# A change to a kernel

A Trainium2 kernel in Tile for eight cores. Each change is traced through the code before it is run; then its result is given, and at the end why.

## The inputs

From the reference program:

~~~python
kernel_name = 'mk_seq_preln_d1_jaxref_r4_1f2186'
~~~

The reference program's inputs, by name, type and shape, before any split over the cores:

~~~text
L0_attn_x: bfloat16 [1, 4096, 512]
L0_attn_A_log: bfloat16 [512, 16]
L0_attn_D: bfloat16 [512]
L0_attn_x_proj_w: bfloat16 [160, 512]
L0_attn_dt_proj_w: bfloat16 [512, 128]
L0_attn_dt_proj_b: bfloat16 [512]
L0_ffn_router_logits: bfloat16 [512, 8]
L0_ffn_gating_einsum: bfloat16 [8, 2, 512, 512]
L0_ffn_linear: bfloat16 [8, 512, 512]
L0_ffn_per_expert_scale: bfloat16 [8]
L0_ffn_router_scale: bfloat16 [512]
~~~

## The kernel

This version passes the check below.

~~~python
import concourse.tile as tile
import concourse.bass as bass
from concourse import mybir
F32 = mybir.dt.float32
BF = mybir.dt.bfloat16
OP = mybir.AluOpType
AF = mybir.ActivationFunctionType
AX = mybir.AxisListType
ET = mybir.EngineType
G = [list(range(8))]
MESH = ("core_a", "core_b", "hbm")
CH = [128, 128, 128, 128]
NC = len(CH)
BASE = [8 * sum(CH[:c]) for c in range(NC)]
def input_shard_spec():
    return {
        "L0_attn_A_log": (MESH, None),
        "L0_ffn_gating_einsum": (MESH, None, None, None),
    }
def kernel(tc, ins, outs):
    nc = tc.nc
    x = ins["L0_attn_x"]
    out = outs[0]
    pid = nc.sync.partition_id()
    dld = [nc.dram_tensor(f"dld{c}", [64, 8, n], F32) for c, n in enumerate(CH)]
    bcd = [nc.dram_tensor(f"bcd{c}", [32, 8, n], F32) for c, n in enumerate(CH)]
    rud = [nc.dram_tensor(f"rud{c}", [128, 8, n], BF) for c, n in enumerate(CH)]
    yrd = [nc.dram_tensor(f"yrd{c}", [n, 8, 64], F32) for c, n in enumerate(CH[:-1])]
    ogd = [nc.dram_tensor(f"ogd{c}", [n, 8, 512], BF) for c, n in enumerate(CH)]
    with tc.sbuf_pool(name="w", bufs=1) as W, tc.sbuf_pool(name="sc", bufs=2) as A:
        early_cm = tc.sbuf_pool(name="early", bufs=1)
        E = early_cm.__enter__()
        xb = W.tile([128, NC, 512], BF, name="xb")
        wx = E.tile([128, 512], BF, name="wx")
        wbc = E.tile([32, 512], BF, name="wbc")
        wdt = E.tile([128, 4, 128], BF, name="wdt")
        bt = W.tile([8, 2, 64], BF, name="bt")
        gl = E.tile([128, 8, 512], BF, name="gl")
        dbc = W.tile([128, 512], BF, name="dbc")
        alog = E.tile([8, 128], BF, name="alog")
        rw = E.tile([128, 4, 8], BF, name="rw")
        rs = E.tile([4, 128], BF, name="rs")
        pes = W.tile([128, 8], BF, name="pes")
        def ldx(c):
            n = CH[c]
            nc.sync.dma_start(out=xb[0:n, c, :], in_=x[0, bass.ds(pid * n + BASE[c], n), :])
        nc.scalar.dma_start(out=wx[:], in_=ins["L0_attn_x_proj_w"][0:128, :])
        nc.scalar.dma_start(out=wdt[:], in_=ins["L0_attn_dt_proj_w"].rearrange("(a p) r -> p a r", p=128))
        ldx(0)
        nc.sync.dma_start(out=wbc[:], in_=ins["L0_attn_x_proj_w"][128:160, :])
        for k in range(2):
            nc.sync.dma_start(out=bt[:, k, :], in_=ins["L0_attn_dt_proj_b"].rearrange("(s d) -> s d", s=8))
        nc.sync.dma_start(out=gl[:], in_=ins["L0_ffn_gating_einsum"][0].rearrange("g (a p) f -> p (g a) f", p=128))
        nc.sync.dma_start(out=alog[:], in_=ins["L0_attn_A_log"].rearrange("(j d) n -> j (d n)", j=8))
        nc.sync.dma_start(out=dbc[:], in_=ins["L0_attn_D"][:].partition_broadcast(128))
        for c in range(1, NC):
            ldx(c)
        nc.sync.dma_start(out=rw[:], in_=ins["L0_ffn_router_logits"].rearrange("(a p) e -> p a e", p=128))
        nc.sync.dma_start(out=rs[:], in_=ins["L0_ffn_router_scale"].rearrange("(a p) -> a p", p=128))
        nc.sync.dma_start(out=pes[:], in_=ins["L0_ffn_per_expert_scale"][:].partition_broadcast(128))
        nhalf = W.tile([128, 1], F32, name="nhalf")
        idb = W.tile([128, 128], BF, name="idb")
        idf = W.tile([128, 128], F32, name="idf")
        seld = W.tile([128, 8, 128], BF, name="seld")
        idd = W.tile([128, 2, 128], BF, name="idd")
        sel32 = W.tile([128, 4, 32], F32, name="sel32")
        nc.vector.memset(nhalf[:], -0.5)
        kw = dict(allow_small_or_imprecise_dtypes=True)
        it = E.tile([128, 128], F32, name="it")
        nc.gpsimd.iota(it[:], pattern=[[-1, 128]], base=0, channel_multiplier=1, **kw)
        nc.vector.tensor_scalar(idf[:], it[:], 0.0, None, OP.is_equal)
        nc.vector.tensor_copy(idb[:], idf[:])
        it2 = E.tile([128, 2, 2, 64], F32, name="it2")
        nc.gpsimd.iota(it2[:], pattern=[[-64, 2], [0, 2], [-1, 64]], base=0, channel_multiplier=1, **kw)
        nc.vector.tensor_scalar(idd[:], it2[:].rearrange("p a b c -> p a (b c)"), 0.0, None, OP.is_equal)
        def consts():
            t1 = E.tile([128, 1024], BF, name="t1")
            it3 = E.tile([128, 8, 8, 16], BF, name="it3")
            nc.gpsimd.iota(it3[:], pattern=[[-8, 8], [-1, 8], [0, 16]], base=0, channel_multiplier=1, **kw)
            i3 = it3[:].rearrange("p a b c -> p (a b c)")
            nc.vector.tensor_scalar(t1[:], i3, 0.0, None, OP.is_equal)
            nc.vector.scalar_tensor_tensor(seld[:].rearrange("p a b -> p (a b)"), i3, 64.0, t1[:], OP.is_equal, OP.add)
            it5 = E.tile([128, 4, 32], F32, name="it5")
            t2 = E.tile([128, 128], F32, name="t2")
            nc.gpsimd.iota(it5[:], pattern=[[128, 4], [-16, 32]], base=0, channel_multiplier=1, **kw)
            i5 = it5[:].rearrange("p a b -> p (a b)")
            nc.vector.tensor_scalar(t2[:], i5, 0.0, None, OP.is_ge)
            nc.vector.scalar_tensor_tensor(sel32[:].rearrange("p a b -> p (a b)"), i5, 15.0, t2[:], OP.is_le, OP.mult)
        wxT = W.tile([128, 4, 128], BF, name="wxT")
        wbcT = W.tile([128, 4, 32], BF, name="wbcT")
        wdtT = W.tile([128, 8, 2, 64], BF, name="wdtT")
        asc = W.tile([128, 8], F32, name="asc")
        rwf = W.tile([128, 4, 8], F32, name="rwf")
        wg = W.tile([128, 8, 4, 1024], BF, name="wg")
        hlast = W.tile([128, 8], F32, name="hlast")
        recu0 = A.tile([128, 8, CH[0]], BF, name="recu")
        yrl = W.tile([128, 8, 64], F32, name="yrl")
        shared = [d[:] for d in dld + bcd + rud + yrd + ogd] + [wg[:].rearrange("p r a h -> p (r a h)"), recu0[:].rearrange("p a b -> p (a b)"), yrl[:].rearrange("p a b -> p (a b)")]
        cc_cm = tc.collective(replica_groups=G, shared_outs=shared, sems=5 * NC + 4)
        cc = cc_cm.__enter__()
        sems = list(cc.sems)
        def exchange(dst, src, **kw):
            sem = sems.pop()
            inc = cc.remote_dma_broadcast_einops(dst, src, remote_sem=sem, **kw)
            cc.wait_inc(sem, inc, acquire=[dst])
        A2A = dict(rearrange="R P S F -> S P R F")
        AG = dict(repeat="R p f -> S p R f")
        with tc.psum_pool(name="qps", bufs=1) as Q:
            def bank(tag, shape, dt=F32):
                return Q.tile(shape, dt, name=tag, bufs=2 if tag == "gp" else 1)
            xds, recus, BCs = {}, {}, {}
            def prologue(c):
                n = CH[c]
                st = A.tile([128, 6], F32, name="st")
                mv = A.tile([128, 2], F32, name="mv")
                rstd = A.tile([128, 1], F32, name="rstd")
                xc = xb[0:n, c, :]
                nc.vector.bn_stats(st[0:n], xc)
                nc.vector.bn_aggr(mv[0:n], st[0:n])
                nc.vector.tensor_scalar(rstd[0:n], mv[0:n, 1:2], 1e-5, None, OP.add)
                nc.gpsimd.tensor_tensor(rstd[0:n], rstd[0:n], nhalf[0:n], OP.pow)
                yield 1
                u = A.tile([128, 512], F32, name="u", bufs=1)
                uh = A.tile([128, 512], BF, name="uh", bufs=1)
                ul = A.tile([128, 512], BF, name="ul", bufs=1)
                nc.vector.tensor_scalar(u[0:n], xc, mv[0:n, 0:1], rstd[0:n], OP.subtract, OP.mult)
                nc.scalar.copy(uh[0:n], u[0:n])
                yield 1
                nc.vector.tensor_sub(ul[0:n], u[0:n], uh[0:n])
                uT = A.tile([128, 4, 2, n], BF, name="uT", bufs=1)
                for k, src in enumerate((uh, ul)):
                    tp = bank(("tk", "gp")[c == 0], [128, 4, n], BF)
                    for a in range(4):
                        nc.tensor.transpose(tp[:, a, :], src[0:n, a * 128:(a + 1) * 128], idb[0:n, 0:n])
                    nc.scalar.copy(uT[:, :, k, :], tp[:])
                    if k == 0:
                        yield 1
                xd = A.tile([128, 512], F32, name="xd")
                nc.gpsimd.tensor_mul(xd[0:n], u[0:n], dbc[0:n])
                nc.gpsimd.tensor_add(xd[0:n], xd[0:n], xc)
                xds[c] = xd
                yield 1
                def proj(dst, w):
                    for k in range(2):
                        for a in range(4):
                            nc.tensor.matmul(dst[:], w[:, a, :], uT[:, a, k, :], start=(a + k == 0), stop=(a + k == 4))
                ps_r = bank(("tk", "gp")[c == 0], [128, n])
                proj(ps_r, wxT)
                drh = A.tile([128, n], BF, name="drh", bufs=1)
                drl = A.tile([128, n], BF, name="drl", bufs=1)
                nc.scalar.copy(drh[:], ps_r[:])
                nc.vector.tensor_sub(drl[:], ps_r[:], drh[:])
                ps_b = bank(("tk", "gp")[c == 0], [32, n])
                proj(ps_b, wbcT)
                paybc = A.tile([32, n], F32, name="paybc", bufs=1)
                nc.scalar.copy(paybc[:], ps_b[:])
                exchange(bcd[c][:], paybc[:], **AG)
                yield "exp"
                sp = A.tile([128, 8, n], F32, name="sp", bufs=1)
                payu = A.tile([128, 8, n], BF, name="payu", bufs=1)
                for hf in range(2):
                    ps = bank(("tk", "gp")[c == 0], [128, 4, n])
                    for i in range(4):
                        s = 4 * hf + i
                        nc.tensor.matmul(ps[:, i, :], bt[:].rearrange("p a b -> p (a b)"), idb[0:8, s:s + 1].broadcast_to([8, n]), start=True, stop=False)
                        lw = wdtT[:, s].rearrange("p a b -> p (a b)")
                        nc.tensor.matmul(ps[:, i, :], lw, drh[:], start=False, stop=False)
                        nc.tensor.matmul(ps[:, i, :], lw, drl[:], start=False, stop=True)
                    nc.scalar.activation(sp[:, 4 * hf:4 * hf + 4, :], ps[:], AF.Softplus)
                yield 1
                for hf in range(2):
                    pu = bank(("tk", "gp")[c == 0], [128, 4, n])
                    for i in range(4):
                        s = 4 * hf + i
                        for k in range(2):
                            nc.tensor.matmul(pu[:, i, :], idd[:, s % 2, :], uT[:, s // 2, k, :], start=(k == 0), stop=(k == 1))
                    sl = slice(4 * hf, 4 * hf + 4)
                    nc.vector.tensor_mul(payu[0:64, sl, :], sp[0:64, sl, :], pu[0:64])
                    nc.vector.tensor_mul(sp[64:128, sl, :], sp[64:128, sl, :], pu[64:128])
                    nc.scalar.copy(payu[64:128, sl, :], sp[64:128, sl, :])
                    if hf == 0:
                        exchange(dld[c][:], sp[0:64], **A2A)
                yield 1
                for hf in range(2):
                    sl = slice(4 * hf, 4 * hf + 4)
                    nc.vector.tensor_sub(payu[64:128, sl, :], sp[64:128, sl, :], payu[64:128, sl, :])
                if c == 0:
                    exchange(recu0[:], payu[:], **A2A)
                else:
                    exchange(rud[c][:], payu[:], **A2A)
                yield 4
                ldbc(c)
            def ldbc(c):
                T = 8 * CH[c]
                r = []
                if c == 0:
                    recus[c] = recu0
                else:
                    recus[c] = A.tile([128, 8, CH[c]], BF, name="recu")
                    nc.sync.dma_start(out=recus[c][:], in_=rud[c][:])
                for k in range(2):
                    t = A.tile([128, T], F32, name="Bq" if k == 0 else "Cq")
                    nc.sync.dma_start(out=t[:], in_=bcd[c][16 * k:16 * k + 16].rearrange("p r t -> p (r t)").unsqueeze(0).broadcast_to([8, 16, T]))
                    r.append(t)
                BCs[c] = r
            def wprep():
                tp = bank("gp", [128, 4, 128], BF)
                for a in range(4):
                    nc.tensor.transpose(tp[:, a, :], wx[:, a * 128:(a + 1) * 128], idb[:])
                nc.scalar.copy(wxT[:], tp[:])
                tp = bank("gp", [128, 4, 128], BF)
                for a in range(4):
                    nc.tensor.transpose(tp[:, a, :], wdt[:, a, :], idb[:])
                for k in range(2):
                    nc.vector.tensor_copy(wdtT[:, :, k, :], tp[:].rearrange("p a (s d) -> p (a s) d", s=2))
                tp = bank("up", [128, 4, 32], BF)
                for a in range(4):
                    nc.tensor.transpose(tp[:, a, :], wbc[:, a * 128:(a + 1) * 128], idb[0:32, 0:32])
                nc.scalar.copy(wbcT[:], tp[:])
            def wprep2():
                sm = bank("up", [128, 64], BF)
                nc.tensor.transpose(sm[:, 0:8], alog[:], idb[0:8, 0:8])
                nc.tensor.transpose(sm[:, 32:36], rs[:], idb[0:4, 0:4])
                nc.scalar.activation(asc[:], sm[:, 0:8], AF.Exp)
                nc.vector.tensor_scalar(asc[:], asc[:], -1.0, None, OP.mult)
                rsT = E.tile([128, 4], F32, name="rsT")
                nc.vector.tensor_scalar(rsT[:], sm[:, 32:36], float(512.0 ** -0.5), None, OP.mult)
                for a in range(4):
                    nc.vector.tensor_scalar(rwf[:, a, :], rw[:, a, :], rsT[:, a:a + 1], None, OP.mult)
            wgT = E.tile([128, 4, 1024], BF, name="wgT")
            def wgate(a):
                tpu = Q.tile([128, 2, 512], BF, name="du")
                for m in range(8):
                    nc.tensor.transpose(tpu[:, m // 4, (m % 4) * 128:(m % 4 + 1) * 128], gl[:, m, a * 128:(a + 1) * 128], idb[:])
                nc.vector.tensor_copy(wgT[:, a, :], tpu[:].rearrange("p a b -> p (a b)"))
            def wsend(a):
                exchange(wg[:, :, a, :], wgT[:, a, :], **AG)
            steps = [(c, j) for c in range(NC) for j in range(8)]
            X, Y, DU, yps, yrs = {}, {}, {}, {}, {}
            def ld(s):
                if s >= len(steps):
                    return
                c, j = steps[s]
                T = 8 * CH[c]
                X[s] = A.tile([128, T], F32, name="X", bufs=5)
                nc.sync.dma_start(out=X[s][:], in_=dld[c][8 * j:8 * j + 8].rearrange("p r t -> p (r t)").unsqueeze(1).broadcast_to([8, 16, T]))
            def duB(s):
                if s >= len(steps):
                    return
                c, j = steps[s]
                n = CH[c]
                DU[s] = Q.tile([128, 8 * n], F32, name="du")
                for g in range(2):
                    nc.tensor.matmul(DU[s][:, g * 4 * n:(g + 1) * 4 * n], seld[:, j, :], recus[c][:, 4 * g:4 * g + 4, :], start=True, stop=True)
            def ex(s):
                if s >= len(steps):
                    return
                c, j = steps[s]
                nc.scalar.activation(X[s][:], X[s][:], AF.Exp, scale=asc[:, j:j + 1])
            def db(s):
                if s >= len(steps):
                    return
                c, j = steps[s]
                Y[s] = A.tile([128, 8 * CH[c]], F32, name="Y", bufs=3)
                nc.vector.tensor_mul(Y[s][:], DU[s][:], BCs[c][0][:])
            def sc(s):
                c, j = steps[s]
                T = 8 * CH[c]
                nc.vector.tensor_tensor_scan(Y[s][:], X[s][:], Y[s][:], 0.0 if c == 0 else hlast[:, j:j + 1], OP.mult, OP.add)
            def hl(s):
                if s < 0:
                    return
                c, j = steps[s]
                T = 8 * CH[c]
                if c < NC - 1:
                    nc.scalar.copy(hlast[:, j:j + 1], Y[s][:, T - 1:T])
            def pm(s):
                c, j = steps[s]
                nc.gpsimd.tensor_mul(X[s][:], Y[s][:], BCs[c][1][:])
            def ns(s):
                if s < 0:
                    return
                c, j = steps[s]
                n = CH[c]
                if j == 0:
                    yps[c] = Q.tile([128, 2, 2 * n], F32, name="y")
                for g in range(4):
                    nc.tensor.matmul(yps[c][32 * g:32 * g + 32, j // 4, :], sel32[:, j % 4, :], X[s][:, g * 2 * n:(g + 1) * 2 * n],
                                     start=(j % 4 == 0), stop=(j % 4 == 3), tile_position=(0, 32 * g), skip_group_check=True)
            M = {}
            def post(c):
                n = CH[c]
                ysb = A.tile([128, 2, 2 * n], F32, name="u2T", bufs=1)
                nc.scalar.copy(ysb[:], yps[c][:])
                yield 1
                yT = bank("tk", [128, 2, 2, 128])
                for jh in range(2):
                    for tb in range(2):
                        nc.tensor.transpose(yT[0:n, jh, tb, :], ysb[:, jh, tb * n:(tb + 1) * n], idf[:])
                yt = A.tile([128, 8, 64], F32, name="yt", bufs=1)
                for jh in range(2):
                    nc.scalar.copy(yt[0:n, :, jh * 32:(jh + 1) * 32].rearrange("p (g t) c -> p t g c", t=2),
                                   yT[0:n, jh].rearrange("p t (g c) -> p t g c", g=4))
                if c < NC - 1:
                    yr = A.tile([128, 8, 64], F32, name="yr", bufs=1)
                    exchange(yrd[c][:], yt[0:n], **A2A)
                    yield 3
                    nc.sync.dma_start(out=yr[0:n], in_=yrd[c][:])
                else:
                    yr = yrl
                    exchange(yr[0:n], yt[0:n], **A2A)
                yield 2
                x1 = A.tile([128, 512], F32, name="x1")
                st = A.tile([128, 6], F32, name="st")
                mv = A.tile([128, 2], F32, name="mv")
                rstd = A.tile([128, 1], F32, name="rstd")
                r2 = A.tile([128, 1], F32, name="r2")
                nc.vector.tensor_add(x1[0:n], yr[0:n].rearrange("p a b -> p (a b)"), xds[c][0:n])
                nc.vector.bn_stats(st[0:n], x1[0:n])
                nc.vector.bn_aggr(mv[0:n], st[0:n])
                nc.vector.tensor_scalar(rstd[0:n], mv[0:n, 1:2], 1e-5, None, OP.add)
                nc.gpsimd.tensor_tensor(rstd[0:n], rstd[0:n], nhalf[0:n], OP.pow)
                yield 1
                u2 = A.tile([128, 512], F32, name="u2", bufs=1)
                nc.vector.tensor_scalar(u2[0:n], x1[0:n], mv[0:n, 0:1], rstd[0:n], OP.subtract, OP.mult)
                nc.vector.tensor_mul(r2[0:n], mv[0:n, 1:2], rstd[0:n])
                nc.vector.tensor_mul(r2[0:n], r2[0:n], rstd[0:n])
                nc.vector.tensor_scalar(r2[0:n], r2[0:n], 1e-6, None, OP.add)
                nc.gpsimd.tensor_tensor(r2[0:n], r2[0:n], nhalf[0:n], OP.pow)
                tps = bank("tk", [128, 4, n])
                for a in range(4):
                    nc.tensor.transpose(tps[:, a, :], u2[0:n, a * 128:(a + 1) * 128], idf[0:n, 0:n])
                u2T = A.tile([128, 4, n], F32, name="u2T", bufs=1)
                u2b = A.tile([128, 4, n], BF, name="u2b")
                nc.scalar.copy(u2T[:], tps[:])
                nc.scalar.copy(u2b[:], tps[:])
                yield "exp"
                lps = bank("tk", [128, 8])
                for a in range(4):
                    nc.tensor.matmul(lps[0:n], u2T[:, a, :], rwf[:, a, :], start=(a == 0), stop=(a == 3))
                lg = A.tile([128, 16], F32, name="lg")
                mx = A.tile([128, 8], F32, name="mx")
                nm = A.tile([128, 1], F32, name="nm")
                rep = A.tile([128, 16], F32, name="rep")
                exx = A.tile([128, 8], F32, name="exx")
                wt = A.tile([128, 8], F32, name="wt")
                sm = A.tile([128, 1], F32, name="sm")
                nc.vector.memset(lg[0:n, 8:16], -3e38)
                nc.vector.tensor_scalar(lg[0:n, 0:8], lps[0:n], r2[0:n], None, OP.mult)
                nc.vector.max(mx[0:n], lg[0:n, 0:8])
                nc.vector.tensor_scalar(nm[0:n], mx[0:n, 0:1], -1.0, None, OP.mult)
                nc.vector.memset(mx[0:n, 2:8], -3e38)
                nc.vector.match_replace(rep[0:n], mx[0:n], lg[0:n], 3e38)
                nc.scalar.activation(exx[0:n], lg[0:n, 0:8], AF.Exp, bias=nm[0:n])
                yield 1
                nc.vector.tensor_tensor(wt[0:n], rep[0:n, 0:8], lg[0:n, 0:8], OP.not_equal)
                nc.vector.tensor_mul(wt[0:n], wt[0:n], exx[0:n])
                nc.vector.reduce_sum(sm[0:n], wt[0:n], axis=AX.X)
                nc.vector.reciprocal(sm[0:n], sm[0:n])
                nc.vector.scalar_tensor_tensor(wt[0:n], wt[0:n], sm[0:n], pes[0:n], OP.mult, OP.mult)
                wtp = bank("tk", [8, n])
                nc.tensor.transpose(wtp[:], wt[0:n], idf[0:n, 0:n])
                wT = A.tile([8, n], BF, name="wT", bufs=1)
                nc.vector.tensor_copy(wT[:], wtp[:])
                yield 1
                wb = A.tile([128, 8, n], BF, name="wb")
                for hf in range(2):
                    wbp = bank("tk", [128, 4, n])
                    for i in range(4):
                        e = 4 * hf + i
                        nc.tensor.matmul(wbp[:, i, :], idb[0:8, e:e + 1].broadcast_to([8, 128]), wT[:], start=True, stop=True)
                    nc.scalar.copy(wb[:, 4 * hf:4 * hf + 4, :], wbp[:])
                M[c] = dict(x1=x1, u2b=u2b, wb=wb)
                experts.extend((c, e) for e in range(8))
            experts, GU, ACT_ = [], {}, {}
            def uw(k):
                c, e = k
                m = M[c]
                n = CH[c]
                t = A.tile([128, 4, n], BF, name="u2w", bufs=2)
                nc.gpsimd.tensor_mul(t[:], m["u2b"][:], m["wb"][:, e:e + 1, :].broadcast_to([128, 4, n]))
                m[e] = t
            def gu(k):
                c, e = k
                m = M[c]
                n = CH[c]
                gp = bank("gp", [128, 4, n])
                up = bank("up", [128, 4, n])
                for kk, (dst, src) in enumerate(((gp, m["u2b"]), (up, m[e]))):
                    for h in range(4):
                        for a in range(4):
                            o = kk * 512 + h * 128
                            nc.tensor.matmul(dst[:, h, :], wg[:, e, a, o:o + 128], src[:, a, :], start=(a == 0), stop=(a == 3))
                ub = A.tile([128, 4, n], BF, name="ub")
                nc.scalar.copy(ub[:], up[:])
                GU[k] = (gp, ub)
            def act(k):
                c, e = k
                n = CH[c]
                gp, ub = GU.pop(k)
                ge = A.tile([128, 4, n], BF, name="ge")
                nc.scalar.activation(ge[:], gp[:], AF.Gelu_apprx_tanh)
                ACT_[k] = (ge, ub)
            def mul(k):
                c, e = k
                n = CH[c]
                ge, ub = ACT_.pop(k)
                ac = A.tile([128, 4, n], BF, name="ac")
                nc.vector.tensor_mul(ac[:], ub[:], ge[:])
                ACT_[k] = ac
            def dn(k):
                c, e = k
                n = CH[c]
                ac = ACT_.pop(k)
                if e == 0:
                    M[c]["acc"] = Q.tile([128, 512], F32, name="acc")
                acc = M[c]["acc"]
                for h in range(4):
                    nc.tensor.matmul(acc[0:n], ac[:, h, :], lin[:, e, h, :], start=(e == 0 and h == 0), stop=(e == 7 and h == 3), skip_group_check=True)
                if e == 7:
                    tasks.append(fin(c))
            def fin(c):
                    n = CH[c]
                    acc = M[c]["acc"]
                    ob = A.tile([128, 512], BF, name="ob", bufs=1)
                    nc.vector.tensor_add(ob[0:n], acc[0:n], M[c]["x1"][0:n])
                    exchange(ogd[c][:], ob[0:n], **AG)
                    yield 4
                    nc.sync.dma_start(out=out[0, BASE[c]:BASE[c] + 8 * n, :].rearrange("(r p) f -> p r f", p=n), in_=ogd[c][:])
            p0 = prologue(0)
            next(p0)
            next(p0)
            wprep()
            for _ in p0:
                pass
            consts()
            wprep2()
            for a in range(4):
                wgate(a)
            for s in range(3):
                ld(s)
            man = tc.manual_schedule(engines={ET.PE, ET.Activation, ET.DVE, ET.Pool, ET.SP})
            man.__enter__()
            tasks, idle, done = [], {}, []
            def point(exp=False):
                for t in list(tasks):
                    w = idle.get(id(t), 0)
                    if w == "exp":
                        if not exp:
                            continue
                    elif w > 1:
                        idle[id(t)] = w - 1
                        continue
                    w = next(t, "end")
                    if w == "end":
                        tasks.remove(t)
                        idle.pop(id(t), None)
                        done.append(t)
                    else:
                        idle[id(t)] = w
            ex(0)
            duB(0)
            db(0)
            NS = len(steps)
            pend, cur = [], []
            for s in range(NS):
                even = s % 2 == 0
                if s % 8 == (1 if s >= 8 else 0) and s // 8 + 1 < NC:
                    tasks.append(prologue(s // 8 + 1))
                if even:
                    pend, cur = cur, experts[:2]
                    del experts[:2]
                    for k in cur:
                        if k[1] not in M[k[0]]:
                            uw(k)
                    ex(s + 1)
                    if pend:
                        dn(pend[0])
                elif len(cur) > 1:
                    gu(cur[1])
                point()
                if not even and cur:
                    act(cur[0])
                duB(s + 1)
                ns(s - 1)
                if s % 8 == 0 and s >= 8:
                    tasks.append(post(s // 8 - 1))
                sc(s)
                if even and len(pend) > 1:
                    mul(pend[1])
                hl(s - 1)
                pm(s)
                if even:
                    ex(s + 2)
                point(even)
                db(s + 1)
                if even:
                    if cur:
                        gu(cur[0])
                else:
                    if len(pend) > 1:
                        dn(pend[1])
                    if len(cur) > 1:
                        act(cur[1])
                    if cur:
                        mul(cur[0])
                point()
                if 1 <= s <= 4:
                    wsend(s - 1)
                if s == 5:
                    early_cm.__exit__(None, None, None)
                    lin_cm = tc.sbuf_pool(name="lin", bufs=1, reuse_waits="tile")
                    L = lin_cm.__enter__()
                    lin = L.tile([128, 8, 4, 512], BF, name="lin")
                if 5 <= s <= 12:
                    e = s - 5
                    nc.sync.dma_start(out=lin[:, e], in_=ins["L0_ffn_linear"][e].rearrange("(a p) f -> p a f", p=128))
                ld(s + 3)
            hl(NS - 1)
            ns(NS - 1)
            tasks.append(post(NC - 1))
            if len(pend) > 1 and NS % 2:
                dn(pend[1])
            if len(cur) > 1:
                mul(cur[1])
            prev = cur
            while experts or prev or tasks:
                if experts:
                    k = experts.pop(0)
                    if k[1] not in M[k[0]]:
                        uw(k)
                    gu(k)
                    if experts:
                        uw(experts[0])
                    act(k)
                    mul(k)
                    prev.append(k)
                    if len(prev) > 1:
                        dn(prev.pop(0))
                elif prev:
                    dn(prev.pop(0))
                point(True)
            man.__exit__(None, None, None)
            cc_cm.__exit__(None, None, None)
            lin_cm.__exit__(None, None, None)
~~~

## The check

Each version is built for the chip and then run in the instruction-level simulator with its race detector on. The run must end, and the outputs must be finite and agree with the reference within bounds. A version can fail by a data race, a semaphore race, a deadlock, NaN or inf, wrong values, a read of memory that it has not written, or a refusal by the build. The simulator fills memory that was never written with NaN and refuses most reads of bytes that still belong to an earlier tile. Tile gives a tile its slot at its first write; tiles of one tag take their slots in the order in which the code first writes them, while other ready work may be reordered; a deadlock over slots is found when the kernel is built.

## Change 1, to the kernel above

~~~diff
--- before.py
+++ after.py
@@ -30,7 +30,7 @@
     with tc.sbuf_pool(name="w", bufs=1) as W, tc.sbuf_pool(name="sc", bufs=2) as A:
         early_cm = tc.sbuf_pool(name="early", bufs=1)
         E = early_cm.__enter__()
-        xb = W.tile([128, NC, 512], BF, name="xb")
+        xbs = {}
         wx = E.tile([128, 512], BF, name="wx")
         wbc = E.tile([32, 512], BF, name="wbc")
         wdt = E.tile([128, 4, 128], BF, name="wdt")
@@ -43,18 +43,18 @@
         pes = W.tile([128, 8], BF, name="pes")
         def ldx(c):
             n = CH[c]
-            nc.sync.dma_start(out=xb[0:n, c, :], in_=x[0, bass.ds(pid * n + BASE[c], n), :])
+            xbs[c] = A.tile([128, 512], BF, name="xb")
+            nc.sync.dma_start(out=xbs[c][0:n], in_=x[0, bass.ds(pid * n + BASE[c], n), :])
         nc.scalar.dma_start(out=wx[:], in_=ins["L0_attn_x_proj_w"][0:128, :])
+        nc.scalar.dma_start(out=alog[:], in_=ins["L0_attn_A_log"].rearrange("(j d) n -> j (d n)", j=8))
         nc.scalar.dma_start(out=wdt[:], in_=ins["L0_attn_dt_proj_w"].rearrange("(a p) r -> p a r", p=128))
         ldx(0)
         nc.sync.dma_start(out=wbc[:], in_=ins["L0_attn_x_proj_w"][128:160, :])
         for k in range(2):
             nc.sync.dma_start(out=bt[:, k, :], in_=ins["L0_attn_dt_proj_b"].rearrange("(s d) -> s d", s=8))
         nc.sync.dma_start(out=gl[:], in_=ins["L0_ffn_gating_einsum"][0].rearrange("g (a p) f -> p (g a) f", p=128))
-        nc.sync.dma_start(out=alog[:], in_=ins["L0_attn_A_log"].rearrange("(j d) n -> j (d n)", j=8))
         nc.sync.dma_start(out=dbc[:], in_=ins["L0_attn_D"][:].partition_broadcast(128))
-        for c in range(1, NC):
-            ldx(c)
+        ldx(1)
         nc.sync.dma_start(out=rw[:], in_=ins["L0_ffn_router_logits"].rearrange("(a p) e -> p a e", p=128))
         nc.sync.dma_start(out=rs[:], in_=ins["L0_ffn_router_scale"].rearrange("(a p) -> a p", p=128))
         nc.sync.dma_start(out=pes[:], in_=ins["L0_ffn_per_expert_scale"][:].partition_broadcast(128))
@@ -109,87 +109,114 @@
             def bank(tag, shape, dt=F32):
                 return Q.tile(shape, dt, name=tag, bufs=2 if tag == "gp" else 1)
             xds, recus, BCs = {}, {}, {}
+            sent = set()
             def prologue(c):
                 n = CH[c]
+                early = c < 2
+                def ps(shape, dt=F32):
+                    return bank("gp" if early else "tk", shape, dt)
                 st = A.tile([128, 6], F32, name="st")
                 mv = A.tile([128, 2], F32, name="mv")
                 rstd = A.tile([128, 1], F32, name="rstd")
-                xc = xb[0:n, c, :]
+                xc = xbs[c][0:n]
                 nc.vector.bn_stats(st[0:n], xc)
                 nc.vector.bn_aggr(mv[0:n], st[0:n])
                 nc.vector.tensor_scalar(rstd[0:n], mv[0:n, 1:2], 1e-5, None, OP.add)
+                yield
                 nc.gpsimd.tensor_tensor(rstd[0:n], rstd[0:n], nhalf[0:n], OP.pow)
-                yield 1
+                yield
+                yield "dve"
                 u = A.tile([128, 512], F32, name="u", bufs=1)
                 uh = A.tile([128, 512], BF, name="uh", bufs=1)
                 ul = A.tile([128, 512], BF, name="ul", bufs=1)
                 nc.vector.tensor_scalar(u[0:n], xc, mv[0:n, 0:1], rstd[0:n], OP.subtract, OP.mult)
+                yield
                 nc.scalar.copy(uh[0:n], u[0:n])
-                yield 1
-                nc.vector.tensor_sub(ul[0:n], u[0:n], uh[0:n])
+                yield
                 uT = A.tile([128, 4, 2, n], BF, name="uT", bufs=1)
-                for k, src in enumerate((uh, ul)):
-                    tp = bank(("tk", "gp")[c == 0], [128, 4, n], BF)
+                def tr(k, src):
+                    tp = ps([128, 4, n], BF)
                     for a in range(4):
                         nc.tensor.transpose(tp[:, a, :], src[0:n, a * 128:(a + 1) * 128], idb[0:n, 0:n])
-                    nc.scalar.copy(uT[:, :, k, :], tp[:])
-                    if k == 0:
-                        yield 1
-                xd = A.tile([128, 512], F32, name="xd")
+                    return tp
+                yield "tk"
+                tp = tr(0, uh)
+                yield
+                nc.scalar.copy(uT[:, :, 0, :], tp[:])
+                rel()
+                yield "dve"
+                nc.vector.tensor_sub(ul[0:n], u[0:n], uh[0:n])
+                yield "tk"
+                tp = tr(1, ul)
+                yield
+                nc.scalar.copy(uT[:, :, 1, :], tp[:])
+                rel()
+                xd = A.tile([128, 512], F32, name="xd", bufs=3)
                 nc.gpsimd.tensor_mul(xd[0:n], u[0:n], dbc[0:n])
+                yield
                 nc.gpsimd.tensor_add(xd[0:n], xd[0:n], xc)
                 xds[c] = xd
-                yield 1
                 def proj(dst, w):
                     for k in range(2):
                         for a in range(4):
                             nc.tensor.matmul(dst[:], w[:, a, :], uT[:, a, k, :], start=(a + k == 0), stop=(a + k == 4))
-                ps_r = bank(("tk", "gp")[c == 0], [128, n])
+                yield "tk"
+                ps_r = ps([128, n])
                 proj(ps_r, wxT)
+                yield
                 drh = A.tile([128, n], BF, name="drh", bufs=1)
                 drl = A.tile([128, n], BF, name="drl", bufs=1)
                 nc.scalar.copy(drh[:], ps_r[:])
+                yield "dve"
                 nc.vector.tensor_sub(drl[:], ps_r[:], drh[:])
-                ps_b = bank(("tk", "gp")[c == 0], [32, n])
+                rel()
+                yield "tk"
+                ps_b = ps([32, n])
                 proj(ps_b, wbcT)
+                yield
                 paybc = A.tile([32, n], F32, name="paybc", bufs=1)
                 nc.scalar.copy(paybc[:], ps_b[:])
+                rel()
+                yield
                 exchange(bcd[c][:], paybc[:], **AG)
-                yield "exp"
                 sp = A.tile([128, 8, n], F32, name="sp", bufs=1)
                 payu = A.tile([128, 8, n], BF, name="payu", bufs=1)
                 for hf in range(2):
-                    ps = bank(("tk", "gp")[c == 0], [128, 4, n])
+                    yield "tk"
+                    yield "pre"
+                    p = ps([128, 4, n])
                     for i in range(4):
                         s = 4 * hf + i
-                        nc.tensor.matmul(ps[:, i, :], bt[:].rearrange("p a b -> p (a b)"), idb[0:8, s:s + 1].broadcast_to([8, n]), start=True, stop=False)
+                        nc.tensor.matmul(p[:, i, :], bt[:].rearrange("p a b -> p (a b)"), idb[0:8, s:s + 1].broadcast_to([8, n]), start=True, stop=False)
                         lw = wdtT[:, s].rearrange("p a b -> p (a b)")
-                        nc.tensor.matmul(ps[:, i, :], lw, drh[:], start=False, stop=False)
-                        nc.tensor.matmul(ps[:, i, :], lw, drl[:], start=False, stop=True)
-                    nc.scalar.activation(sp[:, 4 * hf:4 * hf + 4, :], ps[:], AF.Softplus)
-                yield 1
+                        nc.tensor.matmul(p[:, i, :], lw, drh[:], start=False, stop=False)
+                        nc.tensor.matmul(p[:, i, :], lw, drl[:], start=False, stop=True)
+                    yield "exp"
+                    nc.scalar.activation(sp[:, 4 * hf:4 * hf + 4, :], p[:], AF.Softplus)
+                    rel()
                 for hf in range(2):
-                    pu = bank(("tk", "gp")[c == 0], [128, 4, n])
+                    yield "tk"
+                    pu = ps([128, 4, n])
                     for i in range(4):
                         s = 4 * hf + i
                         for k in range(2):
                             nc.tensor.matmul(pu[:, i, :], idd[:, s % 2, :], uT[:, s // 2, k, :], start=(k == 0), stop=(k == 1))
                     sl = slice(4 * hf, 4 * hf + 4)
+                    yield "dve"
                     nc.vector.tensor_mul(payu[0:64, sl, :], sp[0:64, sl, :], pu[0:64])
                     nc.vector.tensor_mul(sp[64:128, sl, :], sp[64:128, sl, :], pu[64:128])
+                    rel()
+                    yield
                     nc.scalar.copy(payu[64:128, sl, :], sp[64:128, sl, :])
                     if hf == 0:
                         exchange(dld[c][:], sp[0:64], **A2A)
-                yield 1
                 for hf in range(2):
                     sl = slice(4 * hf, 4 * hf + 4)
+                    yield "dve"
                     nc.vector.tensor_sub(payu[64:128, sl, :], sp[64:128, sl, :], payu[64:128, sl, :])
-                if c == 0:
-                    exchange(recu0[:], payu[:], **A2A)
-                else:
-                    exchange(rud[c][:], payu[:], **A2A)
-                yield 4
-                ldbc(c)
+                yield
+                exchange(recu0[:] if c == 0 else rud[c][:], payu[:], **A2A)
+                sent.add(c)
             def ldbc(c):
                 T = 8 * CH[c]
                 r = []
@@ -292,52 +319,66 @@
                 n = CH[c]
                 ysb = A.tile([128, 2, 2 * n], F32, name="u2T", bufs=1)
                 nc.scalar.copy(ysb[:], yps[c][:])
-                yield 1
+                yield "tk"
                 yT = bank("tk", [128, 2, 2, 128])
                 for jh in range(2):
                     for tb in range(2):
                         nc.tensor.transpose(yT[0:n, jh, tb, :], ysb[:, jh, tb * n:(tb + 1) * n], idf[:])
+                yield
                 yt = A.tile([128, 8, 64], F32, name="yt", bufs=1)
                 for jh in range(2):
                     nc.scalar.copy(yt[0:n, :, jh * 32:(jh + 1) * 32].rearrange("p (g t) c -> p t g c", t=2),
                                    yT[0:n, jh].rearrange("p t (g c) -> p t g c", g=4))
+                rel()
+                yield
                 if c < NC - 1:
                     yr = A.tile([128, 8, 64], F32, name="yr", bufs=1)
                     exchange(yrd[c][:], yt[0:n], **A2A)
-                    yield 3
+                    for _ in range(5):
+                        yield
                     nc.sync.dma_start(out=yr[0:n], in_=yrd[c][:])
+                    for _ in range(3):
+                        yield
                 else:
                     yr = yrl
                     exchange(yr[0:n], yt[0:n], **A2A)
-                yield 2
+                    for _ in range(4):
+                        yield
                 x1 = A.tile([128, 512], F32, name="x1")
                 st = A.tile([128, 6], F32, name="st")
                 mv = A.tile([128, 2], F32, name="mv")
                 rstd = A.tile([128, 1], F32, name="rstd")
                 r2 = A.tile([128, 1], F32, name="r2")
+                yield "dve"
                 nc.vector.tensor_add(x1[0:n], yr[0:n].rearrange("p a b -> p (a b)"), xds[c][0:n])
                 nc.vector.bn_stats(st[0:n], x1[0:n])
                 nc.vector.bn_aggr(mv[0:n], st[0:n])
                 nc.vector.tensor_scalar(rstd[0:n], mv[0:n, 1:2], 1e-5, None, OP.add)
+                yield
                 nc.gpsimd.tensor_tensor(rstd[0:n], rstd[0:n], nhalf[0:n], OP.pow)
-                yield 1
+                yield
+                yield "dve"
                 u2 = A.tile([128, 512], F32, name="u2", bufs=1)
                 nc.vector.tensor_scalar(u2[0:n], x1[0:n], mv[0:n, 0:1], rstd[0:n], OP.subtract, OP.mult)
                 nc.vector.tensor_mul(r2[0:n], mv[0:n, 1:2], rstd[0:n])
                 nc.vector.tensor_mul(r2[0:n], r2[0:n], rstd[0:n])
                 nc.vector.tensor_scalar(r2[0:n], r2[0:n], 1e-6, None, OP.add)
+                yield "tk"
                 nc.gpsimd.tensor_tensor(r2[0:n], r2[0:n], nhalf[0:n], OP.pow)
                 tps = bank("tk", [128, 4, n])
                 for a in range(4):
                     nc.tensor.transpose(tps[:, a, :], u2[0:n, a * 128:(a + 1) * 128], idf[0:n, 0:n])
+                yield
                 u2T = A.tile([128, 4, n], F32, name="u2T", bufs=1)
                 u2b = A.tile([128, 4, n], BF, name="u2b")
                 nc.scalar.copy(u2T[:], tps[:])
                 nc.scalar.copy(u2b[:], tps[:])
-                yield "exp"
+                rel()
+                yield "tk"
                 lps = bank("tk", [128, 8])
                 for a in range(4):
                     nc.tensor.matmul(lps[0:n], u2T[:, a, :], rwf[:, a, :], start=(a == 0), stop=(a == 3))
+                yield "dve"
                 lg = A.tile([128, 16], F32, name="lg")
                 mx = A.tile([128, 8], F32, name="mx")
                 nm = A.tile([128, 1], F32, name="nm")
@@ -347,31 +388,40 @@
                 sm = A.tile([128, 1], F32, name="sm")
                 nc.vector.memset(lg[0:n, 8:16], -3e38)
                 nc.vector.tensor_scalar(lg[0:n, 0:8], lps[0:n], r2[0:n], None, OP.mult)
+                rel()
                 nc.vector.max(mx[0:n], lg[0:n, 0:8])
                 nc.vector.tensor_scalar(nm[0:n], mx[0:n, 0:1], -1.0, None, OP.mult)
                 nc.vector.memset(mx[0:n, 2:8], -3e38)
                 nc.vector.match_replace(rep[0:n], mx[0:n], lg[0:n], 3e38)
+                nc.vector.tensor_tensor(wt[0:n], rep[0:n, 0:8], lg[0:n, 0:8], OP.not_equal)
+                yield "exp"
                 nc.scalar.activation(exx[0:n], lg[0:n, 0:8], AF.Exp, bias=nm[0:n])
-                yield 1
-                nc.vector.tensor_tensor(wt[0:n], rep[0:n, 0:8], lg[0:n, 0:8], OP.not_equal)
+                yield
+                yield "dve"
                 nc.vector.tensor_mul(wt[0:n], wt[0:n], exx[0:n])
                 nc.vector.reduce_sum(sm[0:n], wt[0:n], axis=AX.X)
                 nc.vector.reciprocal(sm[0:n], sm[0:n])
                 nc.vector.scalar_tensor_tensor(wt[0:n], wt[0:n], sm[0:n], pes[0:n], OP.mult, OP.mult)
+                yield "tk"
                 wtp = bank("tk", [8, n])
                 nc.tensor.transpose(wtp[:], wt[0:n], idf[0:n, 0:n])
+                yield
                 wT = A.tile([8, n], BF, name="wT", bufs=1)
-                nc.vector.tensor_copy(wT[:], wtp[:])
-                yield 1
+                nc.scalar.copy(wT[:], wtp[:])
+                rel()
                 wb = A.tile([128, 8, n], BF, name="wb")
                 for hf in range(2):
+                    yield "tk"
                     wbp = bank("tk", [128, 4, n])
                     for i in range(4):
                         e = 4 * hf + i
                         nc.tensor.matmul(wbp[:, i, :], idb[0:8, e:e + 1].broadcast_to([8, 128]), wT[:], start=True, stop=True)
+                    yield
                     nc.scalar.copy(wb[:, 4 * hf:4 * hf + 4, :], wbp[:])
-                M[c] = dict(x1=x1, u2b=u2b, wb=wb)
-                experts.extend((c, e) for e in range(8))
+                    rel()
+                    if hf == 0:
+                        M[c] = dict(x1=x1, u2b=u2b, wb=wb)
+                    experts.extend((c, e) for e in range(4 * hf, 4 * hf + 4))
             experts, GU, ACT_ = [], {}, {}
             def uw(k):
                 c, e = k
@@ -387,6 +437,8 @@
                 gp = bank("gp", [128, 4, n])
                 up = bank("up", [128, 4, n])
                 for kk, (dst, src) in enumerate(((gp, m["u2b"]), (up, m[e]))):
+                    if kk:
+                        point()
                     for h in range(4):
                         for a in range(4):
                             o = kk * 512 + h * 128
@@ -424,40 +476,53 @@
                     acc = M[c]["acc"]
                     ob = A.tile([128, 512], BF, name="ob", bufs=1)
                     nc.vector.tensor_add(ob[0:n], acc[0:n], M[c]["x1"][0:n])
+                    yield
                     exchange(ogd[c][:], ob[0:n], **AG)
-                    yield 4
+                    for _ in range(6):
+                        yield
                     nc.sync.dma_start(out=out[0, BASE[c]:BASE[c] + 8 * n, :].rearrange("(r p) f -> p r f", p=n), in_=ogd[c][:])
+            lock, tasks, want, man_on = [None], [], {}, [False]
+            def rel():
+                lock[0] = None
+            def point(*kinds):
+                for t in list(tasks):
+                    w = want.get(t)
+                    if w == "tk":
+                        if lock[0] is not None:
+                            continue
+                        lock[0] = t
+                    elif w is not None and w not in kinds and scanning[0]:
+                        continue
+                    w = next(t, "end")
+                    if w == "end":
+                        tasks.remove(t)
+                        want.pop(t, None)
+                    else:
+                        want[t] = w
+            def later():
+                for c in range(2, NC):
+                    yield from prologue(c)
             p0 = prologue(0)
-            next(p0)
-            next(p0)
+            for _ in range(4):
+                next(p0)
             wprep()
             for _ in p0:
                 pass
             consts()
             wprep2()
+            ld(0)
+            ldbc(0)
+            ld(1)
+            ld(2)
+            for _ in prologue(1):
+                pass
             for a in range(4):
                 wgate(a)
-            for s in range(3):
-                ld(s)
+            for c in range(2, NC):
+                ldx(c)
             man = tc.manual_schedule(engines={ET.PE, ET.Activation, ET.DVE, ET.Pool, ET.SP})
             man.__enter__()
-            tasks, idle, done = [], {}, []
-            def point(exp=False):
-                for t in list(tasks):
-                    w = idle.get(id(t), 0)
-                    if w == "exp":
-                        if not exp:
-                            continue
-                    elif w > 1:
-                        idle[id(t)] = w - 1
-                        continue
-                    w = next(t, "end")
-                    if w == "end":
-                        tasks.remove(t)
-                        idle.pop(id(t), None)
-                        done.append(t)
-                    else:
-                        idle[id(t)] = w
+            scanning = [True]
             ex(0)
             duB(0)
             db(0)
@@ -465,26 +530,29 @@
             pend, cur = [], []
             for s in range(NS):
                 even = s % 2 == 0
-                if s % 8 == (1 if s >= 8 else 0) and s // 8 + 1 < NC:
-                    tasks.append(prologue(s // 8 + 1))
+                c, j = steps[s]
+                if s == 0:
+                    tasks.append(later())
                 if even:
                     pend, cur = cur, experts[:2]
                     del experts[:2]
                     for k in cur:
-                        if k[1] not in M[k[0]]:
-                            uw(k)
+                        uw(k)
                     ex(s + 1)
                     if pend:
                         dn(pend[0])
-                elif len(cur) > 1:
-                    gu(cur[1])
-                point()
-                if not even and cur:
-                    act(cur[0])
+                    point("pre")
+                else:
+                    if len(cur) > 1:
+                        gu(cur[1])
+                    point()
+                    if cur:
+                        act(cur[0])
                 duB(s + 1)
                 ns(s - 1)
-                if s % 8 == 0 and s >= 8:
-                    tasks.append(post(s // 8 - 1))
+                if j == 0 and c > 0:
+                    tasks.append(post(c - 1))
+                point()
                 sc(s)
                 if even and len(pend) > 1:
                     mul(pend[1])
@@ -492,19 +560,23 @@
                 pm(s)
                 if even:
                     ex(s + 2)
-                point(even)
+                    point("dve", "exp")
+                else:
+                    point("dve")
                 db(s + 1)
                 if even:
                     if cur:
                         gu(cur[0])
+                    point()
                 else:
                     if len(pend) > 1:
                         dn(pend[1])
+                    point()
                     if len(cur) > 1:
                         act(cur[1])
                     if cur:
                         mul(cur[0])
-                point()
+                point("dve")
                 if 1 <= s <= 4:
                     wsend(s - 1)
                 if s == 5:
@@ -515,12 +587,14 @@
                 if 5 <= s <= 12:
                     e = s - 5
                     nc.sync.dma_start(out=lin[:, e], in_=ins["L0_ffn_linear"][e].rearrange("(a p) f -> p a f", p=128))
+                if j == 4 and c + 1 < NC:
+                    assert c + 1 in sent, c
+                    ldbc(c + 1)
                 ld(s + 3)
+            scanning[0] = False
             hl(NS - 1)
             ns(NS - 1)
             tasks.append(post(NC - 1))
-            if len(pend) > 1 and NS % 2:
-                dn(pend[1])
             if len(cur) > 1:
                 mul(cur[1])
             prev = cur
@@ -532,6 +606,7 @@
                     gu(k)
                     if experts:
                         uw(experts[0])
+                    point()
                     act(k)
                     mul(k)
                     prev.append(k)
@@ -539,7 +614,7 @@
                         dn(prev.pop(0))
                 elif prev:
                     dn(prev.pop(0))
-                point(True)
+                point()
             man.__exit__(None, None, None)
             cc_cm.__exit__(None, None, None)
             lin_cm.__exit__(None, None, None)
~~~

### Trace

1. The hunks, in order.
- `xb` leaves pool W (`[128, NC, 512]` BF) for tag "xb" of pool A, two slots, with `xbs[c]` per chunk.
- The `alog` load moves to the scalar queue. Only `ldx(0)` and `ldx(1)` stay early; `ldx(2)` and `ldx(3)` come before `man`.
- `prologue` is cut into more yields, named "tk", "dve", "exp", "pre"; early chunks use bank tag "gp", later ones "tk"; "xd" gets `bufs=3`; `ldbc` leaves it and `sent` is added.
- `post` is cut the same way, with counted bare yields; `wT` is copied on ScalarE; experts are released in two halves.
- `gu` gains a `point()` between its halves; `fin` gets new yields.
- `lock`, `rel`, a new `point(*kinds)` and `later()` appear; `prologue(1)` runs before `man`.
- The step loop has five points per step plus the one inside `gu`; `ldbc(c + 1)` runs at `j == 4` behind an assert; the tail is adjusted.

2. Space and early loads. `xb` was 4 × 1024 = 4096 bytes per partition and is now 2 × 1024 = 2048. "xd" grows by one 2048-byte slot. The sum is unchanged. `ldx(2)` and `ldx(3)` reuse slots whose last readers, `nc.gpsimd.tensor_add(xd[0:n], xd[0:n], xc)` of chunks 0 and 1, are already traced. `alog` is still written before `wprep2` transposes it.

3. Semaphores. Per chunk there are three exchanges in `prologue`, one in `post` and one in `fin`: 20, plus four `wsend`. `sems=5 * NC + 4` is 24. This closes.

4. Operands. `nc.scalar.copy(wT[:], wtp[:])` reads PSUM and writes SBUF on ScalarE, which the Trainium skill's PSUM page allows. GpSimd gains no PSUM operand.

5. Notation for running the generators. P1 to P5 are the points of a step and G is the one in `gu`. Kind "pre" is admitted only at even P1, "dve" at P3 and P5, "exp" at even P3. A bare yield resumes at any point, and "tk" when the lock is free. In `list(tasks)`, `later` comes first.

6. `prologue(2)` from s=0. Statistics run at s0 P1, `u` at s0 P5, the transposes at s1 P3 and s2 P1, xd at s2 P2, `ps_r` at s2 P4, `drl` at s3 P3, `ps_b` at s3 P4, the bcd exchange at s4 P1. It takes the lock at s4 P2 and waits for "pre" until s6 P1. Softplus 0 is at s6 P3, the second matmul group at s8 P1, softplus 1 at s8 P3.

7. `post(0)` joins at s8 before P2. `ysb` is at P2. At P3 `later` releases the lock and `post(0)` takes it for `yT`; `yt` is at P4, the exchange at P5. Five yields bring the `yr` load to s9 P5. The "dve" request comes at s10 P3, and `x1` is added at s10 P5. Meanwhile `later` does `pu` at s8 P5 and s9 P5, and ends `prologue(2)` at s11 P4, where the same `next` starts `prologue(3)`. `assert c + 1 in sent` at s12 holds for 2.

8. Can "xd" deadlock? xd(3) needs xd(0), whose last reader is the `x1` add at s10 P5. `prologue(3)` writes xd at s13 P5, later on. It closes.

9. When do chunk 0's experts become available? `post(0)`: `u2` s11 P3, `tps` P4, `u2T` P5, `lps` s12 P1, `lg` s12 P3. Its "exp" request is made at that P3, so `exx` waits for s14 P3; `wt` is at s14 P5, which leaves it asking for "tk". `prologue(3)`: `u` s12 P3, first transpose s13 P1, second s13 P4, `ps_r` s14 P2, `drl` s14 P5, also asking for "tk". At s15 P1 `later`, first in the list, takes the lock for `ps_b` and releases it at P2, where `post(0)` does `wtp`. `wT` is at P3. At P4 `later` takes the lock again and yields "pre", so it keeps it. Its matmuls run at s16 P1 and softplus at s16 P3. Only then does `post(0)` get `wbp`; the copy and the first `experts.extend` fall at s16 P4.

10. That is after `pend, cur = cur, experts[:2]` of s=16. The pairs are taken at s=18 (e0, e1), 20, 22 and 24 (e6, e7). The second half is released at s18 G, before it is needed. `dn` runs one even/odd pair later: (0,6) at the top of s=26, (0,7) by `dn(pend[1])` at s=27 between P3 and P4. Only there does `tasks.append(fin(0))` happen, and its `tensor_add(ob..., M[c]["x1"][0:n])` is at s27 P4.

11. `post(1)` joins at s16. `ysb` at P2 needs "u2T" free, and its last reader `lps` was at s12. `yT` s16 P4, exchange s17 P1, `yr` load s18 P1, `x1` at s18 P5, `lg` s20 P3, `exx` s22 P3, `wt` s22 P5, `wtp` s23 G, end at s23 P5. `prologue(3)` ends at s20 G, so the assert at s=20 holds. The lock is free at s=24.

12. `post(2)` joins at s24 before P2: `ysb` P2, `yT` P3, `yt` G, exchange P4, further yields at P5 and s25 G, P1, P2; `yr` load at s25 P3, then P4 and P5. At s26 P1 it asks for "dve". At s26 P3 it issues `nc.vector.tensor_add(x1[0:n], ...)`, the first write of x1(2).

13. Is an x1 slot free there? The tile is `A.tile([128, 512], F32, name="x1")` with the pool's two slots. x1(0) is kept in `M[0]` until the ob add at s27 P4; x1(1) is kept in `M[1]`, and its `fin` comes later still. So x1(2) needs the release of x1(0), which depends on a VectorE add traced after it. `man` fixes the order of `ET.DVE`, so VectorE must issue x1(2) first. The add it waits for stands behind it on the same engine, a cycle. The slack would have to be three "dve" points (s26 P3, s26 P5, s27 P3), so a miscount of one point does not remove it.

14. Remaining places. `ldbc(2)` at s12 takes recu, Bq and Cq slots whose chunk-0 readers ended by s=7. The st/mv/rstd tiles of `prologue(3)` replace those of `prologue(2)`, last read at s0 P5. The `wb` halves are written before their `uw`. `rel()` is always called by the lock's owner.

15. Weighing: the only fault found is the slot cycle on "x1", fixed by trace order and so present on every schedule. The forecast is a deadlock over slots, reported while the kernel is built, with chunk 2's `x1` add waiting for chunk 0's `fin`.

Verdict before the run: it deadlocks (chance of passing: 7 in 100).

### Result

The version deadlocked.

~~~text
concourse.bass_interp.DeadlockException: Deadlock detected!
Tile x1_1691 (needed by I-1708, InstTensorTensor from kernel.py::353) is waiting for a slot of tag 'x1' (without tag= or offset=, a tile's tag is its name) of pool 'sc' (bufs=2); all of that tag's slots are held by x1_1123, x1_799.
If the tiles on a line above must be live at the same time, raise bufs= for their tag or give some of them another tag.
Core 0, ins I-1709, InstBNStats from kernel.py::354 deadlocked waiting for instruction I-1708, InstTensorTensor from kernel.py::353 to complete in instruction I-1709
Core 0, ins I-1710, InstBNStatsAggregate from kernel.py::355 deadlocked waiting for instruction I-1709, InstBNStats from kernel.py::354 to complete in instruction I-1710
Core 0, ins I-1711, InstTensorScalarPtr from kernel.py::356 deadlocked waiting for instruction I-1710, InstBNStatsAggregate from kernel.py::355 to complete in instruction I-1711
Core 0, ins I-1713, InstTensorTensor from kernel.py::292 deadlocked waiting for instruction I-1711, InstTensorScalarPtr from kernel.py::356 to start in instruction I-1713
Core 0, ins I-1732, InstTensorTensor from kernel.py::358 deadlocked waiting for instruction I-1711, InstTensorScalarPtr from kernel.py::356 to complete in instruction I-1732
Core 0, ins I-1752, InstTensorScalarPtr from kernel.py::362 deadlocked waiting for instruction I-1708, InstTensorTensor from kernel.py::353 to complete in instruction I-1752
Core 0, ins I-1752, InstTensorScalarPtr from kernel.py::362 deadlocked waiting for instruction I-1710, InstBNStatsAggregate from kernel.py::355 to complete in instruction I-1752
Core 0, ins I-1752, InstTensorScalarPtr from kernel.py::362 deadlocked waiting for instruction I-1732, InstTensorTensor from kernel.py::358 to complete in instruction I-1752
Core 0, ins I-1752, InstTensorScalarPtr from kernel.py::362 deadlocked waiting for instruction I-1713, InstTensorTensor from kernel.py::292 to start in instruction I-1752
[cut]
~~~

## Trying a fix

Step 13 found it: x1_1691, needed by I-1708, is chunk 2's; x1_799 and x1_1123 are chunks 0 and 1. I-1709 to I-1711 and I-1752 follow. A repair can use storage without that wait: four "xd" slots, x1 in place, instead of a third x1 slot costing 2048 bytes.

~~~diff
--- before.py
+++ after.py
@@ -152,5 +152,5 @@
                 nc.scalar.copy(uT[:, :, 1, :], tp[:])
                 rel()
-                xd = A.tile([128, 512], F32, name="xd", bufs=3)
+                xd = A.tile([128, 512], F32, name="xd", bufs=4)
                 nc.gpsimd.tensor_mul(xd[0:n], u[0:n], dbc[0:n])
                 yield
@@ -345,5 +345,5 @@
                     for _ in range(4):
                         yield
-                x1 = A.tile([128, 512], F32, name="x1")
+                x1 = xds[c]
                 st = A.tile([128, 6], F32, name="st")
                 mv = A.tile([128, 2], F32, name="mv")
~~~

Four chunks get four slots, so neither xd(3) nor a sum waits for a release. The sum is the only reader of xd and may overwrite it element by element. One xd slot is added and two x1 slots vanish, saving 2048 bytes. u2b(2) and wb(2) come after chunk 0's last uses, and the chunk 3 tiles after chunk 1's. The remaining risk is a miscount in the tail or a fault hidden by the build error. Chance of passing: 87 in 100.

The patched version passed the check.

The pass confirms that the sums can live in the "xd" slots; nothing was run on a chip. The patch cures the fault: with four chunks and `bufs=4`, no sum waits for chunk 0's `fin`, and no order is added. "The sum is the only reader of xd" is false: `nc.gpsimd.tensor_add(xd[0:n], xd[0:n], xc)` reads it too, earlier. The cure gives up slot reuse: a fifth chunk would wait again.

## Why change 1 failed

By the check's rule a tile takes its slot at its first write, and in this kernel `man` keeps each engine's instructions in the order of the code. The wait for a slot must therefore not lead to a later instruction of the same engine.

The passing kernel also held x1 in two slots, but it had no lock. There the first experts appear at the first point of s13 and `fin(0)` adds at the last point of s23, before `post(2)` joins in s24.

On a chip. The build stops while the instructions are being ordered, so no program exists and nothing reaches a chip.

The trace in hindsight. The forecast was right. Step 13 decided it, on the counts of steps 9, 10 and 12, and the recount gives the same places. One clause of step 14 is too wide: `prologue(0)` and `prologue(1)` are driven by plain `next` calls, never take the lock and still call `rel()`. This is harmless, because the lock is free then. The patched version leaves the placement of the points as it was and passes, so late experts alone were not a fault; they became one through the two x1 slots.

To carry over. Where the order of each engine is fixed by the code, count for each tile the step at which its last reader is issued against the step at which the tile that takes over its slot (here, for x1 with two slots and one tile per chunk, the one two chunks later) is first written. Where generators share one lock, a task that holds it while waiting for a rare point can push that reader past the write. If an input tile of the same shape has no later reader, computing in place with a slot per chunk removes the wait.
